# A change to a kernel

A Trainium2 kernel in raw Bass. Each change is traced through the code before it is run; then its result is given, and at the end why.

## The inputs

The reference program's inputs, by name, type and shape:

~~~text
x: float32 [16, 256, 320]
ctx_2048: float32 [16, 256, 512]
fside_S_0: float32 [256]
L0_xattn_Wq: float32 [320, 320]
L0_xattn_Wk: float32 [512, 320]
L0_xattn_Wv: float32 [512, 320]
L0_xattn_Wk_ip: float32 [512, 320]
L0_xattn_Wv_ip: float32 [512, 320]
L0_xattn_Wout: float32 [320, 320]
L0_xattn_bout: float32 [320]
L1_xattn_W_q: float32 [320, 320]
L1_xattn_W_k: float32 [512, 320]
L1_xattn_W_v: float32 [512, 320]
L1_xattn_W_k_ip: float32 [512, 320]
L1_xattn_W_v_ip: float32 [512, 320]
L1_xattn_W_out: float32 [320, 320]
L1_xattn_b_out: float32 [320]
~~~

## The kernel

This version passes the check below. Parts that the changes do not touch are left out, as marked.

~~~python
from contextlib import ExitStack
import concourse.bass as bass
from concourse import mybir
F32 = mybir.dt.float32
F32R = mybir.dt.float32r
I32 = mybir.dt.int32
ALU = mybir.AluOpType
ACT = mybir.ActivationFunctionType
AX = mybir.AxisListType
B, S, C, CD, H, D = 16, 256, 320, 512, 20, 16
T = 256
HG = 4
NGRP = H // HG
SLOT = 32
CK, CC = 112, (0, 112, 208)
TWICE = 3 * CK - C
CO, TWICE_O = (0, 112, 209), 3 * CK - C - 1
MT = [(0, 112), (112, 112), (224, 96)]
OF_GROUP = ((0,), (0, 1), (1,), (1, 2), (2,))
KC = CD // 128
Q_PARTS = (0, 1, 0)
K_PARTS = (0, 0, 1)
KQ, KM = 65, 65
STACKS = 2 * len(Q_PARTS)
LEAD, ROWS = 11, 2
SCALE = float(D) ** -0.5
EPS = 1e-12
ROOT_STEPS, ROOT_SEED = 12, float(0x5f3759df)
NP = 8
S1, G1 = B * H, B * NGRP
T0, T1 = -2 * H, 2 * S1 + 4 * H
NT0, NI0, NV0, TRK0 = 77, T - 77, D + 1, KM + 4
NT, NI, NV, TRK1 = T - 4, 4, D + 6, KM + 2
N2 = NT - 128
NIP = B * NI
NS, NZ = 4, 6
AT0 = dict(q=(-9, -5, -1), k=(-8, -4, 0), spill=(-7, -3, 1), x_in=-22, xts=-14, c_in=-15, cts=-1, tl=2, norm=3, g0=3, tpt=4,
           sem=6, v=(10, 14, 18), xb_in=53, num=44, hst=49, htl=50, om=(64, 67), y=(65, 68), yt=(72, 73), out=69, out_t=74)
AT1 = dict(q=(0, 4, 9), k=(1, 5, 10), spill=(2, 6, 11), x_in=-22, xts=-9, c_in=-15, ctn=-4, cts=-2, v=(6, 8), gr=(12, 13), gl=(13, 14),
           kbd=9, scm=17, vip_in=38, vip=46, cmb=48, rs=((48, 49, 50, 51, 52, 53), (48, 49, 50, 51, 52, 53)), inv=56, f0=60, f2=61, sub=64, tx=65, sum=68, f1=71,
           ptt=72, hst=(74, 76), htl=(75, 77), om=(78, 82), y=(79, 83), out=84, xb_in=66)
NORM, ONCE = -9, -6
ROOTS = tuple(range(2 * H, 2 * H + 32, 4))
FILL0, WV0, WO0 = 4 - H, (-7 - H, -3 - H), -8
WQ_IN, WQ_HI, WQ_LO = S1 - 39, S1 - 35, S1 - 34
WK_IN, WK_HI, WK_LO = S1 - 38, S1 - 33, S1 - 32
WV_IN, WV_HI, WV_LO = S1 - 28, S1 - 24, S1 - 23
WO_IN, WO_HI, WO_LO = S1 + 28, S1 + 32, S1 + 33
MASKS_IN, SMALL, PADS, SEL_IN = S1 - 21, S1 - 19, S1 - 30, S1 - 16
ONES_OF = (S1 - 18, S1 + 2)
def of0(t, off):
    b, r = divmod(t - off, H)
    return b + 1 if r == 0 and 0 <= b + 1 < B else None
def of1(t, off):
    return of0(t - S1, off)
def both(t, off0, off1):
    return [b for b in (of0(t, off0), None if of1(t, off1) is None else B + of1(t, off1)) if b is not None]
def due_group(t, off, lo=0, hi=2 * G1):
    g, r = divmod(t - off, HG)
    return g if r == 0 and lo <= g < hi else None
def stacked(b):
    return 16 * STACKS * b + (16 if b > B else 0)
def mrows(g):
    return 16 * (g // 2 + 1)
class Ring:
    def __init__(self, banks):
        self.banks, self.freed, self.until, self.bank = banks, [None] * len(banks), [T0] * len(banks), {}
    def take(self, key, freed, until, among):
        n = min(range(among), key=lambda i: self.until[i])
        free, self.freed[n], self.until[n] = self.freed[n], freed, until
        self.bank[key] = self.banks[n]
        return self.bank[key], free
def product(e, out, pairs):
    for n, (lhs, rhs) in enumerate(pairs):
        ins = e.matmul(out, lhs, rhs, start=(n == 0), stop=(n == len(pairs) - 1))
    return ins
def product3(e, out, lhs, rhs, cut_l, cut_r, chunks):
    return product(e, out, [(cut_l(lhs[i], c), cut_r(rhs[j], c)) for c in range(chunks) for i, j in ((0, 0), (1, 0), (0, 1))])
def semaphores(nc, ctx, names):
    return {n: ctx.enter_context(nc.semaphore("s_" + n)) for n in names.split()}
def whole(w_dr):
    return w_dr.rearrange("(k p) n -> p k n", p=128)
def build(nc, ctx, a, parts_h, sel_h, rows_h, vall, x1, x1_t, out):
    def tiles(stack):
        def sb(name, shape, dt=F32):
            return stack.enter_context(nc.sbuf_tensor(name, shape, dt))
        def pair(name, shape):
            return sb(name + "H", shape, F32R), sb(name + "L", shape, F32R)
        return sb, pair
    with ExitStack() as raw:
        sb, _ = tiles(raw)
        WQR, WKR, WVR, WOR = ([sb(f"{n}R{i}", [128, k, C]) for i in range(2)] for n, k in (("WQ", 3), ("WK", KC), ("WV", KC), ("WO", 3)))
    sb, pair = tiles(ctx)
    WQ, WK, WV, WO = pair("WQ", [128, 3, C]), pair("WK", [128, KC, C]), pair("WV", [128, KC, C]), pair("WO", [128, 3, C])
    IDENT, MASK, HALF = sb("IDENT", [128, 128]), sb("MASK", [128, 2]), sb("HALF", [128, NIP])
    XT, XTS = sb("XT", [128, 3, S]), pair("XTS", [128, 3, S])
    CT, CTS = sb("CT", [128, KC, T]), pair("CTS", [128, KC, T])
    QKF, PARTS = sb("QKF", [128, 3, 2 * S]), sb("PARTS", [128, 3, 2, 2 * S], F32R)
    QS, KS = sb("QS", [TRK0, H, S], F32R), sb("KS", [TRK0, H, T], F32R)
    MX, MN, NH = sb("MX", [128, 2, 2, 2 * HG]), sb("MN", [128, 2, 2, 4 * HG], F32R), sb("NH", [128, 2, 8 * HG])
    P, PVS = sb("P", [128, NP, 2 * S]), sb("PVS", [128, 2 * S])
    HS, HT, XB = sb("HS", [128, 2, C + 1]), pair("HT", [128, 3, S]), sb("XB", [128, 2, C])
    VB = sb("VB", [128, 2, 2, H, SLOT])
    KIP, RN = sb("KIP", [128, 3, NIP]), sb("RN", [128, 2, NIP])
    ZS = [sb(f"ZS{k}", [128, S]) for k in range(3)]
    with ExitStack() as first:
        sb, pair = tiles(first)
        with ExitStack() as raw:
            WVIR = [raw.enter_context(nc.sbuf_tensor(f"WVIR{i}", [128, KC, C], F32)) for i in range(2)]
        WVI = pair("WVI", [128, KC, C])
        VA, TA, ST = sb("VA", [NT0, 2, H, SLOT]), sb("TA", [128, 2, 2 * S]), sb("ST", [128, 2, 2 * S])
        SN, TMP = sb("SN", [128, 2, 2, NI0]), sb("TMP", [128, 2, 2, NI0])
        G0, TP, TPT, TPM = sb("G0", [NT0, T]), sb("TP", [128, 2, NT0]), sb("TPT", [NT0, S]), sb("TPM", [128, 4, 2])
        ON0 = sb("ON0", [128, 2, 2, 2, H * NV0])
        YT = sb("YT", [128, 3, S])
        R1, IPONE = sb("R1", [128, 2, 2, H]), sb("IPONE", [128, H])
    with ExitStack() as second:
        sb, pair = tiles(second)
        PH, KMASK, KBD = sb("PH", [128, NS, 2 * S], F32R), sb("KMASK", [128, 8, 4]), sb("KBD", [128, 3, 8, 4])
        VMASK, E21 = sb("VMASK", [80, C]), sb("E21", [128, SLOT])
        sb("in_wvi", [128, 32])
        SC, RZ = sb("SC", [128, 3, 2, 80]), sb("RZ", [128, 2, H])
        sb("in_va", [128, 118])
        VIP = sb("VIP", [80, 2, C + 1])
        PM, ZP = sb("PM", [128, 2, 2 * S]), sb("ZP", [128, 2, 2 * S])
        GH, GL = sb("GH", [128, 2, 3, 128], F32R), sb("GL", [128, 2, 3, 128], F32R)
        ZS += [sb(f"ZS{k}", [128, S]) for k in range(3, 5)]
        sb("in_tp", [128, 58])
        ON1, FU, NRM = sb("ON1", [128, 2, 2, H * NV]), sb("FU", [128, 5, 2, 80]), sb("NRM", [128, 4, 2, H])
        PT, FM = sb("PT", [80, S]), sb("FM", [128, 3, 2, H])
    ZS += [PVS[:, S:2 * S]]
    def bank(name):
        return ctx.enter_context(nc.psum_tensor(name, [128, 512], F32))
    NAT = [bank(f"NAT{k}") for k in range(2)]
    TR = [bank(f"TR{k}") for k in range(2)]
    PV = bank("PV")
    ring = Ring([bank(f"MISC{k}") for k in range(2)] + [bank("GP")])
    GP = ring.banks[2]
    def take(key, freed, t, slots=None):
        return ring.take(key, freed, t + (slots or (1.3 if t < S1 else 0.8)), 3 if t < S1 - 2 else 2)
    flat = P[:, :, :].rearrange("p r n -> p (r n)")
    ki_raw, vi_raw = (flat[:, n:n + KC * C].rearrange("p (k n) -> p k n", n=C) for n in (0, KC * C))
    CIP, SQ = (flat[:, n:n + KC * NIP].rearrange("p (k n) -> p k n", n=NIP) for n in (2 * KC * C, 2 * KC * C + KC * NIP))
    ONES, VALL = flat[:, 3072:3200], flat[0:NIP, 3200:3200 + C]
    q = semaphores(nc, ctx, "w_q w_k w_v w_o w_rest sel x_in c_in xn_in spilled0 spilled1 spilled2 stack0 stack1 stack2 stack3 stack4 "
                   "mrow0 mrow1 mxw0 mxw1 store store_t fill clear clear_q w_hi w_lo xt_hi xt_lo ct_hi ct_lo qk qk_f qk_hi qk_lo "
                   "tl tpm texp tp tpt tpts g0 g0s snm sn stm st vm v nat mx nh nm tr sum exp pv pvs ont on "
                   "rec num hs hst ht_hi ht_lo om y yt yts w_cip w_ip once once_s once_q norm rn vall_out "
                   "sel_h clear1 w1_q w1_k w1_v w1_o w1_m w1_hi w1_lo ready pads vfix gr vc gh gl ctn vip_in vip kbd scm sc ph pm gp zp zs "
                   "cmb g0z fill0 nrm fu fexp tx ptt pt")
    FILLS = 6
    block = ctx.enter_context(nc.Block())
    def of_v(b):
        return 3 * min(b, B) + 2 * max(b - B, 0)
    def heads_of(b):
        return ON1[:, b % 2, :, :].rearrange("p a (h s) -> p a h s", s=NV)
    def tr_free(e, s):
        if s >= 2:
            e.wait_ge(q["sum"] if s - 2 < S1 else q["exp"], s - 1)
    def root_step(e, b, n):
        z, y, w = NRM[:, 0, :, :], NRM[:, 1, :, :], NRM[:, 2, :, :]
        if n == 0:
            if b == 0:
                e.wait_ge(q["hs"], B)
                e.wait_ge(q["pv"], G1)
            e.wait_ge(q["on"], G1 + NGRP * (b + 1))
            e.tensor_scalar(z, heads_of(b)[:, :, :, D + 5], 1e-30, None, ALU.max).then_inc(q["nrm"], 1)
# ... lines 168 to 179 left out
    def parts_low(e, b, m):
        mn, w = MT[m][1], S + T if b < B else S + NT
        e.tensor_tensor(PARTS[0:mn, m, 1, 0:w], QKF[0:mn, m, 0:w], PARTS[0:mn, m, 0, 0:w].bitcast(F32), ALU.subtract).then_inc(q["qk_lo"], 1)
    @block.tensor
    def _(e):
        for t in range(T0, T1):
            for off, lo, hi, width in ((HG + 4, 0, G1, 4), (HG + 5, G1, 2 * G1, 2)):
                g = due_group(t, off, lo, hi)
                if g is not None:
                    k, free = take(("on", g), (q["on"], g + 1), t, 0.5)
                    e.wait_ge(*free)
                    e.wait_ge(q["pvs"], g + 1)
                    for i in range(width):
                        ins = e.transpose(k[:, i * 128:(i + 1) * 128], PVS[:, i * 128:(i + 1) * 128], IDENT[:, :])
                    ins.then_inc(q["ont"], 1)
            b = of0(t, AT0["hst"])
            if b is not None:
                for i in range(2):
                    k, free = take(("hst", b, i), (q["ht_lo"], 2 * b + i + 1), t, 1.5 + 0.2 * i)
                    e.wait_ge(*free)
                    if i == 0:
                        e.wait_ge(q["hs"], b + 1)
                    for c, c0 in enumerate(CO):
                        ins = e.transpose(k[0:CK, c * 128:(c + 1) * 128], HS[:, i, c0:c0 + CK], IDENT[:, :])
                    ins.then_inc(q["hst"], 1)
            b = of0(t, AT0["sem"])
# ... lines 206 to 219 left out
            if 0 <= s < 2 * S1:
                b, h = divmod(s, H)
                if s == 0:
                    e.wait_ge(q["w_rest"], 3 * 16)
# ... lines 224 to 322 left out
            for i, off in enumerate(AT1["hst"]):
                b = of1(t, off)
                if b is not None:
                    k, free = take(("hst", B + b, i), (q["ht_lo"], 2 * (B + b) + i + 1), t, 1.4)
# ... lines 327 to 335 left out
            for i in range(2):
                for b in both(t, AT0["om"][i], AT1["om"][i]):
# ... lines 338 to 343 left out
                    e.wait_ge(q["ht_lo"], 2 * b + i + 1)
# ... lines 345 to 384 left out
            if b is not None:
                k, free = take(("tpt", b), (q["tpts"], b + 1), t)
                e.wait_ge(*free)
                if b == 0:
                    e.wait_ge(q["w_rest"], 3 * 16)
# ... lines 390 to 451 left out
    def _(e):
# ... lines 453 to 458 left out
        for t in range(T0, T1):
            g = due_group(t, HG + 4, 0, G1)
            if g is not None:
                b, hg = divmod(g, NGRP)
                if b >= 2 and hg == 0:
                    e.wait_ge(q["hs"], b - 1)
                e.wait_ge(q["ont"], g + 1)
                e.copy(ON0[:, b % 2, :, :, :].rearrange("p v a (h s) -> p (v a) h s", s=NV0)[:, :, HG * hg:HG * hg + HG, :],
                       ring.bank["on", g][:, :].rearrange("p (v h s) -> p v h s", v=4, s=SLOT)[:, :, :, 0:NV0]).then_inc(q["on"], 1)
            g = due_group(t, HG + 5, G1)
            if g is not None:
                b, hg = divmod(g - G1, NGRP)
                if g == G1:
                    e.wait_ge(q["hs"], B)
                if b >= 2 and hg == 0:
                    e.wait_ge(q["tx"], b - 1)
                e.wait_ge(q["ont"], g + 1)
                e.copy(heads_of(b)[:, :, HG * hg:HG * hg + HG, :],
                       ring.bank["on", g][:, 0:256].rearrange("p (v h s) -> p v h s", v=2, s=SLOT)[:, :, :, 0:NV]).then_inc(q["on"], 1)
            b = of0(t, AT0["hst"])
            if b is not None:
                for i in range(2):
                    if b:
                        e.wait_ge(q["om"], 2 * (b - 1) + i + 1)
                    e.wait_ge(q["hst"], 2 * b + i + 1)
                    e.copy(HT[0][0:CK, :, i * 128:(i + 1) * 128],
                           ring.bank["hst", b, i][0:CK, 0:384].rearrange("p (c q) -> p c q", c=3)).then_inc(q["ht_hi"], 1)
            b = of0(t, AT0["sem"])
# ... lines 487 to 512 left out
            for off, lo, hi, width in ((HG + 1, 0, G1, 2 * S), (HG + 3, G1, 2 * G1, S)):
                g = due_group(t, off, lo, hi)
                if g is not None:
                    if g:
                        e.wait_ge(q["ont"], g)
                    e.wait_ge(q["pv"], g + 1)
                    e.copy(PVS[:, 0:width], PV[:, 0:width]).then_inc(q["pvs"], 1)
            for m in range(3):
# ... lines 521 to 540 left out
            if b is not None:
                if b == 0:
                    e.wait_ge(q["store_t"], 48 * B)
                else:
                    e.wait_ge(q["hst"], 2 * (B + b))
                e.wait_ge(q["ptt"], b + 1)
                e.copy(PT[:, :], ring.bank["ptt", b][0:80, 0:S]).then_inc(q["pt"], 1)
            for i in range(2):
                b = of1(t, AT1["hst"][i])
                if b is not None:
                    b += B
                    if b:
                        e.wait_ge(q["om"], 2 * (b - 1) + i + 1)
                    e.wait_ge(q["hst"], 2 * b + i + 1)
                    e.copy(HT[0][0:CK, :, i * 128:(i + 1) * 128],
                           ring.bank["hst", b, i][0:CK, 0:384].rearrange("p (c q) -> p c q", c=3)).then_inc(q["ht_hi"], 1)
# ... lines 557 to 685 left out
    def _(e):
# ... lines 687 to 695 left out
        for t in range(T0, T1):
# ... lines 697 to 700 left out
            for n, off in enumerate(AT1["gl"]):
                b = of1(t, off)
                if b is not None:
# ... lines 704 to 711 left out
                    else:
                        e.tensor_tensor(GL[0:N2, p, 2, 0:N2], k[0:N2, 0:N2], GH[0:N2, p, 2, 0:N2].bitcast(F32), ALU.subtract).then_inc(q["gl"], 1)
            for i in range(2):
                for b in both(t, AT0["htl"], AT1["htl"][i]):
                    if b:
                        e.wait_ge(q["om"], 2 * (b - 1) + i + 1)
                    e.wait_ge(q["ht_hi"], 2 * b + i + 1)
# ... lines 719 to 726 left out
                    e.tensor_tensor(XB[:, i, :], ring.bank["om", b, i][:, 0:C], XB[:, i, :], ALU.add).then_inc(q["y"], 1)
# ... lines 728 to 773 left out
            if b is not None:
                if b == 0:
                    e.wait_ge(q["hs"], B)
                    e.wait_ge(q["pv"], G1)
                else:
                    e.wait_ge(q["tx"], b)
                e.wait_ge(q["on"], G1 + NGRP * (b + 1))
                e.reciprocal(RZ[:, :, :], heads_of(b)[:, :, :, D]).then_inc(q["cmb"], 1)
            F = [FU[:, k, :, :].rearrange("p a (h n) -> p a h n", n=4) for k in range(5)]
            b = of1(t, AT1["inv"])
# ... lines 784 to 788 left out
            if b is not None:
# ... lines 790 to 792 left out
                e.tensor_tensor(F[0], heads_of(b)[:, :, :, D + 1:D + 5], NRM[:, 3, :, :].unsqueeze(3).broadcast_to([128, 2, H, 4]),
                                ALU.mult).then_inc(q["fu"], 1)
            b = of1(t, AT1["f2"])
            if b is not None:
                if b == 0:
                    e.wait_ge(q["store_t"], 48 * B)
# ... lines 799 to 822 left out
            if b is not None:
                e.wait_ge(q["hst"], 2 * (B + b))
# ... lines 825 to 867 left out
            if 0 <= s < S1:
# ... lines 869 to 871 left out
                e.scalar_tensor_tensor(PM[:, s % 2, :], P[:, (S1 + s) % NP, :], 2.0, PH[:, s % NS, :].bitcast(F32), ALU.mult,
                                       ALU.subtract).then_inc(q["pm"], 1)
            b = of0(t, AT0["num"])
            if b is not None:
                if b:
                    e.wait_ge(q["hs"], b)
                e.wait_ge(q["on"], NGRP * (b + 1))
                for v in range(2):
                    e.reciprocal(R1[:, v, :, :], ON0[:, b % 2, v, :, :].rearrange("p a (h s) -> p a h s", s=NV0)[:, :, :, D]).then_inc(q["rec"], 1)
                e.wait_ge(q["rec"], 4 * b + 2)
                for i in range(2):
                    e.tensor_scalar(R1[:, 1, i, :], R1[:, 1, i, :], MASK[:, i:i + 1], None, ALU.mult).then_inc(q["rec"], 1)
# ... lines 884 to 899 left out
            if t == FILL0:
                e.wait_ge(q["fill0"], 2)
                e.memset(VA[:, :, :, D:D + 1], 1.0).then_inc(q["fill"], 1)
                e.wait_ge(q["w_rest"], 3 * 16)
                e.tensor_copy(VB[:, :, 0, :, D], IPONE[:, :].unsqueeze(1).broadcast_to([128, 2, H])).then_inc(q["fill"], 1)
                e.memset(VB[:, :, 1, :, D:D + 1], 1.0).then_inc(q["fill"], 1)
                e.memset(HS[:, :, C:C + 1], 1.0).then_inc(q["fill"], 1)
                e.memset(ONES, 1.0).then_inc(q["fill"], 1)
                e.memset(HALF[:, :], 0.5).then_inc(q["fill"], 1)
            if t == WV0[0]:
                e.wait_ge(q["w_hi"], 2)
# ... lines 911 to 922 left out
                e.tensor_scalar(RN[:, 0, :], RN[:, 1, :], EPS, 2.0, ALU.max, ALU.mult).then_inc(q["rn"], 1)
# ... lines 924 to 939 left out
    def _(e):
# ... lines 941 to 943 left out
        for t in range(T0, T1):
            s = t - 2 - S1
            if 0 <= s < S1:
                if s == 0:
                    e.wait_ge(q["stm"], B)
                if s == NZ - 1:
                    e.wait_ge(q["ont"], G1)
# ... lines 951 to 960 left out
            b = of0(t, AT0["num"])
            if b is not None:
                e.wait_ge(q["rec"], 4 * b + 4)
                for v in range(2):
                    x = ON0[:, b % 2, v, :, :].rearrange("p a (h s) -> p a h s", s=NV0)[:, :, :, 0:D]
                    e.tensor_tensor(x, x, R1[:, v, :, :].unsqueeze(3).broadcast_to([128, 2, H, D]), ALU.mult).then_inc(q["num"], 1)
                o = ON0[:, b % 2, :, :, :].rearrange("p v a (h s) -> p v a h s", s=NV0)
                if b:
                    e.wait_ge(q["hst"], 2 * b)
                e.wait_ge(q["num"], 2 * b + 2)
                e.tensor_tensor(HS[:, :, 0:C].rearrange("p a (h d) -> p a h d", d=D), o[:, 0, :, :, 0:D], o[:, 1, :, :, 0:D],
                                ALU.add).then_inc(q["hs"], 1)
# ... lines 973 to 993 left out
                e.tensor_tensor(SQ, CIP, CIP, ALU.mult).then_inc(q["once_q"], 1)
# ... lines 995 to 998 left out
                    e.tensor_tensor(RN[:, 1, own], RN[:, 0, own], HALF[:, 0:8], ALU.pow).then_inc(q["once_q"], 1)
# ... lines 1000 to 1031 left out
    def _(e):
        def load_x(b):
            for c, c0 in enumerate(CC):
                src = a["x_t"][b, c0:c0 + CK, :] if b < B else x1_t[b - B, c0:c0 + CK, :]
                e.dma_start(XT[0:CK, c, :], src).then_inc(q["x_in"], 16)
        def load_ctx(b):
            e.dma_start(CT[:, :, :], a["ctx_t"][b % B].rearrange("(k q) t -> q k t", q=128)).then_inc(q["c_in"], 16)
        def load_rows(dst, w, sem):
            for c, c0 in enumerate(CC):
                e.dma_start(dst[TWICE * (c // 2):CK, c, :], w[c0 + TWICE * (c // 2):c0 + CK, :]).then_inc(sem, 16)
        def load_out(dst, w, bias, sem):
            for c, c0 in enumerate(CC):
                e.dma_start(dst[TWICE_O * (c // 2):CK - c // 2, c, :], w[c0 + TWICE * (c // 2):c0 + CK, :]).then_inc(sem, 16)
            e.dma_start(dst[CK - 1:CK, 2, :], bias).then_inc(sem, 16)
        def spill(b, m):
            m0, mn = MT[m]
            e.wait_ge(q["qk_lo"], 3 * b + m + 1)
            for i in range(2):
                e.dma_start(parts_h[b % 2, i, :, m0:m0 + mn, :].rearrange("j r t -> r j t"),
                            PARTS[0:mn, m, :, i * S:(i + 1) * S].bitcast(F32)).then_inc(q[f"spilled{m}"], 16)
        def stack(b, hg):
            h0, h1 = HG * hg, HG * hg + HG
            for r in range(len(Q_PARTS)):
                for i, dst, parts in ((0, QS, Q_PARTS), (1, KS, K_PARTS)):
                    e.dma_start(dst[16 * r:16 * r + 16, h0:h1, :].bitcast(F32),
                                parts_h[b % 2, i, parts[r], D * h0:D * h1, :].rearrange("(h d) t -> d h t", d=D)).then_inc(q[f"stack{hg}"], 16)
# ... lines 1058 to 1063 left out
        e.dma_start(MASK[:, :], a["mask"]).then_inc(q["w_rest"], 16)
        e.dma_start(IPONE[:, :], a["ip_rows"]).then_inc(q["w_rest"], 16)
        e.dma_start(sel_h[0:4, :], a["sel0"]).then_inc(q["sel_h"], 16)
        e.dma_start(sel_h[4:6, :], a["sel1"]).then_inc(q["sel_h"], 16)
        e.dma_start(WVR[1][:, :, :], whole(a["L0_xattn_Wv"])).then_inc(q["w_v"], 16)
        e.dma_start(WVIR[1][:, :, :], whole(a["L0_xattn_Wv_ip"])).then_inc(q["w_v"], 16)
# ... lines 1070 to 1079 left out
        for t in range(T0, T1):
# ... lines 1081 to 1095 left out
            if g is not None:
# ... lines 1097 to 1102 left out
                if b == B:
                    e.dma_start(KS[KM:TRK1, HG * hg:HG * hg + HG, :].bitcast(F32),
                                sel_h[4:6, :].unsqueeze(1).broadcast_to([2, HG, T])).then_inc(q[f"stack{hg}"], 16)
            for m in range(3):
                for b in both(t, AT0["spill"][m], AT1["spill"][m]):
# ... lines 1108 to 1115 left out
            if b is not None:
                if b < 2:
                    e.wait_ge(q["ready"], 4)
                if b:
                    e.wait_ge(q["vip"], b)
                if b >= 2:
                    e.wait_ge(q["hst"], 2 * (B + b - 1))
# ... lines 1123 to 1185 left out
        for hg in range(NGRP):
            e.wait_ge(q[f"stack{hg}"], stacked(2 * B))
def program(nc, a, out):
    x1 = nc.dram_tensor("x1", (B, S, C), F32, kind="Internal").ap()
    x1_t = nc.dram_tensor("x1_t", (B, C, S), F32, kind="Internal").ap()
    parts = nc.dram_tensor("qk_parts", (2, 2, 2, C, S), F32, kind="Internal").ap()
    sel = nc.dram_tensor("row_sel", (6, T), F32, kind="Internal").ap()
    rows = nc.dram_tensor("max_rows", (2, 32, 128), F32, kind="Internal").ap()
    vall = nc.dram_tensor("v_ip", (B * 4, C), F32, kind="Internal").ap()
    with ExitStack() as ctx:
        build(nc, ctx, a, parts, sel, rows, vall, x1, x1_t, out)
def kernel(**inputs):
    import numpy as np
    import concourse.bacc as _bacc
    from concourse.bass_utils import run_bass_kernel_spmd as _run
    arr = {k: np.ascontiguousarray(v) for k, v in inputs.items()}
    ctx2048 = arr.pop("ctx_2048")
    arr["x_t"] = np.ascontiguousarray(arr["x"].transpose(0, 2, 1))
    arr["ctx_t"] = np.ascontiguousarray(ctx2048.transpose(0, 2, 1))
    arr["ctx_ip_t"] = np.ascontiguousarray(ctx2048[:, -4:, :].transpose(2, 0, 1).reshape(CD, B * 4))
    arr["bias0"] = np.ascontiguousarray(arr.pop("L0_xattn_bout").reshape(1, C))
    arr["bias1"] = np.ascontiguousarray(arr.pop("L1_xattn_b_out").reshape(1, C))
    arr["ident"] = np.eye(128, dtype=np.float32)
    for n, nt in ((0, 77), (1, T - 4)):
        s = np.zeros((2, 2 - n, T), np.float32)
        s[:, 0, :nt] = 1
        if n == 0:
            s[:, 1, nt:] = 1
        arr[f"sel{n}"] = s.reshape(-1, T)
    arr["ip_rows"] = np.repeat((np.arange(128) >= 77).astype(np.float32)[:, None], H, axis=1)
    arr["mask"] = np.ascontiguousarray(arr.pop("fside_S_0").reshape(2, 128).T)
    arr["kmask"] = np.ascontiguousarray(np.repeat((np.arange(128)[:, None] // D == np.arange(8)[None, :])
                                                  .astype(np.float32)[:, :, None], 4, axis=2))
    arr["vmask"] = (np.arange(80)[:, None] // 4 == np.arange(C)[None, :] // D).astype(np.float32)
    nc = _bacc.Bacc("TRN2", target_bir_lowering=False, num_devices=1)
    arrays, args = {}, {}
    for name, v in arr.items():
        arrays[f"in_{name}"] = v
        args[name] = nc.dram_tensor(f"in_{name}", v.shape, mybir.dt.from_np(v.dtype), kind="ExternalInput").ap()
    out = nc.dram_tensor("out_0", (B, S, C), F32, kind="ExternalOutput").ap()
    program(nc, args, out)
    r = _run(nc, [arrays], core_ids=[0])
    return r.results[0]["out_0"]
~~~

## The check

Each version is built for the chip and then run in the instruction-level simulator with its race detector on. The run must end, and the outputs must be finite and agree with the reference within bounds. A version can fail by a data race, a semaphore race, a deadlock, NaN or inf, wrong values, a read of memory that it has not written, or a refusal by the build. The simulator fills memory that was never written with NaN and refuses most reads of bytes that still belong to an earlier tile.

## Change 1, to the kernel above

~~~diff
--- before.py
+++ after.py
@@ -35,7 +35,7 @@
 NIP = B * NI
 NS, NZ = 4, 6
 AT0 = dict(q=(-9, -5, -1), k=(-8, -4, 0), spill=(-7, -3, 1), x_in=-22, xts=-14, c_in=-15, cts=-1, tl=2, norm=3, g0=3, tpt=4,
-           sem=6, v=(10, 14, 18), xb_in=53, num=44, hst=49, htl=50, om=(64, 67), y=(65, 68), yt=(72, 73), out=69, out_t=74)
+           sem=6, v=(10, 14, 18), xb_in=53, pv_out=HG + 2, sum_in=46, rec=48, rs_out=50, rows_in=(52, 54, 56), mul=(54, 56, 58), hi=(55, 57, 59), lo=(56, 58, 60), om=(64, 67), y=(65, 68), yt=(72, 73), out=69, out_t=74)
 AT1 = dict(q=(0, 4, 9), k=(1, 5, 10), spill=(2, 6, 11), x_in=-22, xts=-9, c_in=-15, ctn=-4, cts=-2, v=(6, 8), gr=(12, 13), gl=(13, 14),
            kbd=9, scm=17, vip_in=38, vip=46, cmb=48, rs=((48, 49, 50, 51, 52, 53), (48, 49, 50, 51, 52, 53)), inv=56, f0=60, f2=61, sub=64, tx=65, sum=68, f1=71,
            ptt=72, hst=(74, 76), htl=(75, 77), om=(78, 82), y=(79, 83), out=84, xb_in=66)
@@ -80,7 +80,7 @@
     return {n: ctx.enter_context(nc.semaphore("s_" + n)) for n in names.split()}
 def whole(w_dr):
     return w_dr.rearrange("(k p) n -> p k n", p=128)
-def build(nc, ctx, a, parts_h, sel_h, rows_h, vall, x1, x1_t, out):
+def build(nc, ctx, a, parts_h, sel_h, rows_h, vall, pv_h, sums_h, x1, x1_t, out):
     def tiles(stack):
         def sb(name, shape, dt=F32):
             return stack.enter_context(nc.sbuf_tensor(name, shape, dt))
@@ -92,7 +92,7 @@
         WQR, WKR, WVR, WOR = ([sb(f"{n}R{i}", [128, k, C]) for i in range(2)] for n, k in (("WQ", 3), ("WK", KC), ("WV", KC), ("WO", 3)))
     sb, pair = tiles(ctx)
     WQ, WK, WV, WO = pair("WQ", [128, 3, C]), pair("WK", [128, KC, C]), pair("WV", [128, KC, C]), pair("WO", [128, 3, C])
-    IDENT, MASK, HALF = sb("IDENT", [128, 128]), sb("MASK", [128, 2]), sb("HALF", [128, NIP])
+    IDENT, MASK, HALF = sb("IDENT", [128, 128]), sb("MASK", [128, 2]), sb("HALF", [128, 8])
     XT, XTS = sb("XT", [128, 3, S]), pair("XTS", [128, 3, S])
     CT, CTS = sb("CT", [128, KC, T]), pair("CTS", [128, KC, T])
     QKF, PARTS = sb("QKF", [128, 3, 2 * S]), sb("PARTS", [128, 3, 2, 2 * S], F32R)
@@ -108,12 +108,17 @@
         with ExitStack() as raw:
             WVIR = [raw.enter_context(nc.sbuf_tensor(f"WVIR{i}", [128, KC, C], F32)) for i in range(2)]
         WVI = pair("WVI", [128, KC, C])
-        VA, TA, ST = sb("VA", [NT0, 2, H, SLOT]), sb("TA", [128, 2, 2 * S]), sb("ST", [128, 2, 2 * S])
+        VA = sb("VA", [NT0, 2, H, SLOT])
+        sb("in_sc", [128, 264])
+        SUMS, MASKR, IPONE = sb("SUMS", [80, 2, 128]), sb("MASKR", [80, 128]), sb("IPONE", [128, H])
+        sb("in_vip", [128, 356])
+        ST = sb("ST", [128, 2, 2 * S])
         SN, TMP = sb("SN", [128, 2, 2, NI0]), sb("TMP", [128, 2, 2, NI0])
         G0, TP, TPT, TPM = sb("G0", [NT0, T]), sb("TP", [128, 2, NT0]), sb("TPT", [NT0, S]), sb("TPM", [128, 4, 2])
-        ON0 = sb("ON0", [128, 2, 2, 2, H * NV0])
-        YT = sb("YT", [128, 3, S])
-        R1, IPONE = sb("R1", [128, 2, 2, H]), sb("IPONE", [128, H])
+        sb("in_gl", [128, 70])
+        TA = sb("TA", [128, 2, 2 * S])
+        sb("in_on1", [128, 704])
+        OT, RB, YT = sb("OT", [CK, 2, 2 * S]), sb("RB", [CK, 2, 2 * S]), sb("YT", [128, 3, S])
     with ExitStack() as second:
         sb, pair = tiles(second)
         PH, KMASK, KBD = sb("PH", [128, NS, 2 * S], F32R), sb("KMASK", [128, 8, 4]), sb("KBD", [128, 3, 8, 4])
@@ -126,7 +131,7 @@
         GH, GL = sb("GH", [128, 2, 3, 128], F32R), sb("GL", [128, 2, 3, 128], F32R)
         ZS += [sb(f"ZS{k}", [128, S]) for k in range(3, 5)]
         sb("in_tp", [128, 58])
-        ON1, FU, NRM = sb("ON1", [128, 2, 2, H * NV]), sb("FU", [128, 5, 2, 80]), sb("NRM", [128, 4, 2, H])
+        ON1, NRM, FU = sb("ON1", [128, 2, 2, H * NV]), sb("NRM", [128, 4, 2, H]), sb("FU", [128, 5, 2, 80])
         PT, FM = sb("PT", [80, S]), sb("FM", [128, 3, 2, H])
     ZS += [PVS[:, S:2 * S]]
     def bank(name):
@@ -145,13 +150,15 @@
     q = semaphores(nc, ctx, "w_q w_k w_v w_o w_rest sel x_in c_in xn_in spilled0 spilled1 spilled2 stack0 stack1 stack2 stack3 stack4 "
                    "mrow0 mrow1 mxw0 mxw1 store store_t fill clear clear_q w_hi w_lo xt_hi xt_lo ct_hi ct_lo qk qk_f qk_hi qk_lo "
                    "tl tpm texp tp tpt tpts g0 g0s snm sn stm st vm v nat mx nh nm tr sum exp pv pvs ont on "
-                   "rec num hs hst ht_hi ht_lo om y yt yts w_cip w_ip once once_s once_q norm rn vall_out "
+                   "rec pv_out sum_in rs_out rows_in0 rows_in1 num hst ht_hi ht_lo om y yt yts w_cip w_ip once once_s once_q norm rn vall_out "
                    "sel_h clear1 w1_q w1_k w1_v w1_o w1_m w1_hi w1_lo ready pads vfix gr vc gh gl ctn vip_in vip kbd scm sc ph pm gp zp zs "
                    "cmb g0z fill0 nrm fu fexp tx ptt pt")
-    FILLS = 6
+    FILLS, PV_OUTS = 8, HG * 16
     block = ctx.enter_context(nc.Block())
     def of_v(b):
         return 3 * min(b, B) + 2 * max(b - B, 0)
+    def of_ht(b, i):
+        return 3 * b + 3 if b < B else 3 * B + 2 * (b - B) + i + 1
     def heads_of(b):
         return ON1[:, b % 2, :, :].rearrange("p a (h s) -> p a h s", s=NV)
     def tr_free(e, s):
@@ -161,9 +168,9 @@
         z, y, w = NRM[:, 0, :, :], NRM[:, 1, :, :], NRM[:, 2, :, :]
         if n == 0:
             if b == 0:
-                e.wait_ge(q["hs"], B)
+                e.wait_ge(q["ht_lo"], 3 * B)
                 e.wait_ge(q["pv"], G1)
-            e.wait_ge(q["on"], G1 + NGRP * (b + 1))
+            e.wait_ge(q["on"], NGRP * (b + 1))
             e.tensor_scalar(z, heads_of(b)[:, :, :, D + 5], 1e-30, None, ALU.max).then_inc(q["nrm"], 1)
             return
         e.wait_ge(q["nrm"], ROOT_STEPS * b + n)
@@ -183,25 +190,14 @@
     @block.tensor
     def _(e):
         for t in range(T0, T1):
-            for off, lo, hi, width in ((HG + 4, 0, G1, 4), (HG + 5, G1, 2 * G1, 2)):
-                g = due_group(t, off, lo, hi)
-                if g is not None:
-                    k, free = take(("on", g), (q["on"], g + 1), t, 0.5)
-                    e.wait_ge(*free)
-                    e.wait_ge(q["pvs"], g + 1)
-                    for i in range(width):
-                        ins = e.transpose(k[:, i * 128:(i + 1) * 128], PVS[:, i * 128:(i + 1) * 128], IDENT[:, :])
-                    ins.then_inc(q["ont"], 1)
-            b = of0(t, AT0["hst"])
-            if b is not None:
+            g = due_group(t, HG + 5, G1)
+            if g is not None:
+                k, free = take(("on", g), (q["on"], g - G1 + 1), t, 0.5)
+                e.wait_ge(*free)
+                e.wait_ge(q["pvs"], g + 1)
                 for i in range(2):
-                    k, free = take(("hst", b, i), (q["ht_lo"], 2 * b + i + 1), t, 1.5 + 0.2 * i)
-                    e.wait_ge(*free)
-                    if i == 0:
-                        e.wait_ge(q["hs"], b + 1)
-                    for c, c0 in enumerate(CO):
-                        ins = e.transpose(k[0:CK, c * 128:(c + 1) * 128], HS[:, i, c0:c0 + CK], IDENT[:, :])
-                    ins.then_inc(q["hst"], 1)
+                    ins = e.transpose(k[:, i * 128:(i + 1) * 128], PVS[:, i * 128:(i + 1) * 128], IDENT[:, :])
+                ins.then_inc(q["ont"], 1)
             b = of0(t, AT0["sem"])
             if b is not None:
                 k, free = take(("sn", b), (q["sn"], b + 1), t, 0.6)
@@ -220,7 +216,7 @@
             if 0 <= s < 2 * S1:
                 b, h = divmod(s, H)
                 if s == 0:
-                    e.wait_ge(q["w_rest"], 3 * 16)
+                    e.wait_ge(q["w_rest"], 4 * 16)
                     e.wait_ge(q["clear"], 3)
                     e.wait_ge(q["clear_q"], 1)
                 if h % HG == 0:
@@ -323,7 +319,7 @@
             for i, off in enumerate(AT1["hst"]):
                 b = of1(t, off)
                 if b is not None:
-                    k, free = take(("hst", B + b, i), (q["ht_lo"], 2 * (B + b) + i + 1), t, 1.4)
+                    k, free = take(("hst", B + b, i), (q["ht_lo"], of_ht(B + b, i)), t, 1.4)
                     e.wait_ge(*free)
                     if i == 0:
                         e.wait_ge(q["tx"], b + 1)
@@ -341,7 +337,7 @@
                         e.wait_ge(q["w_lo"], 4)
                     if i == 0 and b == B:
                         e.wait_ge(q["w1_lo"], 4)
-                    e.wait_ge(q["ht_lo"], 2 * b + i + 1)
+                    e.wait_ge(q["ht_lo"], of_ht(b, i))
                     product3(e, k[:, 0:C], HT, WO, lambda x, c: x[0:CK, c, i * 128:(i + 1) * 128],
                              lambda w, c: w[0:CK, c, :], 3).then_inc(q["om"], 1)
             for i, off in enumerate(AT0["yt"]):
@@ -386,7 +382,7 @@
                 k, free = take(("tpt", b), (q["tpts"], b + 1), t)
                 e.wait_ge(*free)
                 if b == 0:
-                    e.wait_ge(q["w_rest"], 3 * 16)
+                    e.wait_ge(q["w_rest"], 4 * 16)
                 e.wait_ge(q["tp"], b + 1)
                 for i in range(2):
                     ins = e.transpose(k[0:NT0, i * 128:(i + 1) * 128], TP[:, i, :], IDENT[:, :])
@@ -457,32 +453,27 @@
         for c in range(3):
             e.copy(XTS[0][0:CK, c, :], XT[0:CK, c, :]).then_inc(q["xt_hi"], 1)
         for t in range(T0, T1):
-            g = due_group(t, HG + 4, 0, G1)
-            if g is not None:
-                b, hg = divmod(g, NGRP)
-                if b >= 2 and hg == 0:
-                    e.wait_ge(q["hs"], b - 1)
-                e.wait_ge(q["ont"], g + 1)
-                e.copy(ON0[:, b % 2, :, :, :].rearrange("p v a (h s) -> p (v a) h s", s=NV0)[:, :, HG * hg:HG * hg + HG, :],
-                       ring.bank["on", g][:, :].rearrange("p (v h s) -> p v h s", v=4, s=SLOT)[:, :, :, 0:NV0]).then_inc(q["on"], 1)
             g = due_group(t, HG + 5, G1)
             if g is not None:
                 b, hg = divmod(g - G1, NGRP)
-                if g == G1:
-                    e.wait_ge(q["hs"], B)
+                if b == 0 and hg == NGRP - 2:
+                    e.wait_ge(q["ht_lo"], 3 * B)
                 if b >= 2 and hg == 0:
                     e.wait_ge(q["tx"], b - 1)
-                e.wait_ge(q["ont"], g + 1)
+                e.wait_ge(q["ont"], g - G1 + 1)
                 e.copy(heads_of(b)[:, :, HG * hg:HG * hg + HG, :],
                        ring.bank["on", g][:, 0:256].rearrange("p (v h s) -> p v h s", v=2, s=SLOT)[:, :, :, 0:NV]).then_inc(q["on"], 1)
-            b = of0(t, AT0["hst"])
-            if b is not None:
-                for i in range(2):
-                    if b:
-                        e.wait_ge(q["om"], 2 * (b - 1) + i + 1)
-                    e.wait_ge(q["hst"], 2 * b + i + 1)
-                    e.copy(HT[0][0:CK, :, i * 128:(i + 1) * 128],
-                           ring.bank["hst", b, i][0:CK, 0:384].rearrange("p (c q) -> p c q", c=3)).then_inc(q["ht_hi"], 1)
+            for c, off in enumerate(AT0["hi"]):
+                b = of0(t, off)
+                if b is not None:
+                    n, w = 3 * b + c, CK - c // 2
+                    if c == 0:
+                        if b:
+                            e.wait_ge(q["om"], 2 * b)
+                        else:
+                            e.wait_ge(q["fill"], FILLS)
+                    e.wait_ge(q["num"], 2 * n + 2)
+                    e.copy(HT[0][0:w, c, :], OT[0:w, n % 2, 0:S]).then_inc(q["ht_hi"], 1)
             b = of0(t, AT0["sem"])
             if b is not None:
                 if b >= 2:
@@ -513,8 +504,10 @@
             for off, lo, hi, width in ((HG + 1, 0, G1, 2 * S), (HG + 3, G1, 2 * G1, S)):
                 g = due_group(t, off, lo, hi)
                 if g is not None:
-                    if g:
-                        e.wait_ge(q["ont"], g)
+                    if 0 < g <= G1:
+                        e.wait_ge(q["pv_out"], PV_OUTS * g)
+                    elif g:
+                        e.wait_ge(q["ont"], g - G1)
                     e.wait_ge(q["pv"], g + 1)
                     e.copy(PVS[:, 0:width], PV[:, 0:width]).then_inc(q["pvs"], 1)
             for m in range(3):
@@ -542,18 +535,16 @@
                 if b == 0:
                     e.wait_ge(q["store_t"], 48 * B)
                 else:
-                    e.wait_ge(q["hst"], 2 * (B + b))
+                    e.wait_ge(q["hst"], 2 * b)
                 e.wait_ge(q["ptt"], b + 1)
                 e.copy(PT[:, :], ring.bank["ptt", b][0:80, 0:S]).then_inc(q["pt"], 1)
             for i in range(2):
                 b = of1(t, AT1["hst"][i])
                 if b is not None:
-                    b += B
-                    if b:
-                        e.wait_ge(q["om"], 2 * (b - 1) + i + 1)
+                    e.wait_ge(q["om"], 2 * (B + b - 1) + i + 1)
                     e.wait_ge(q["hst"], 2 * b + i + 1)
                     e.copy(HT[0][0:CK, :, i * 128:(i + 1) * 128],
-                           ring.bank["hst", b, i][0:CK, 0:384].rearrange("p (c q) -> p c q", c=3)).then_inc(q["ht_hi"], 1)
+                           ring.bank["hst", B + b, i][0:CK, 0:384].rearrange("p (c q) -> p c q", c=3)).then_inc(q["ht_hi"], 1)
             for i, off in enumerate(AT0["yt"]):
                 b = of0(t, off)
                 if b is not None:
@@ -711,11 +702,20 @@
                                                ALU.subtract).then_inc(q["gl"], 1)
                     else:
                         e.tensor_tensor(GL[0:N2, p, 2, 0:N2], k[0:N2, 0:N2], GH[0:N2, p, 2, 0:N2].bitcast(F32), ALU.subtract).then_inc(q["gl"], 1)
+            for c, off in enumerate(AT0["lo"]):
+                b = of0(t, off)
+                if b is not None:
+                    n, w = 3 * b + c, CK - c // 2
+                    if b and c == 0:
+                        e.wait_ge(q["om"], 2 * b)
+                    e.wait_ge(q["ht_hi"], n + 1)
+                    e.tensor_tensor(HT[1][0:w, c, :], OT[0:w, n % 2, 0:S], HT[0][0:w, c, :].bitcast(F32), ALU.subtract).then_inc(q["ht_lo"], 1)
             for i in range(2):
-                for b in both(t, AT0["htl"], AT1["htl"][i]):
-                    if b:
-                        e.wait_ge(q["om"], 2 * (b - 1) + i + 1)
-                    e.wait_ge(q["ht_hi"], 2 * b + i + 1)
+                b = of1(t, AT1["htl"][i])
+                if b is not None:
+                    b += B
+                    e.wait_ge(q["om"], 2 * (b - 1) + i + 1)
+                    e.wait_ge(q["ht_hi"], of_ht(b, i))
                     e.tensor_tensor(HT[1][0:CK, :, i * 128:(i + 1) * 128],
                                     ring.bank["hst", b, i][0:CK, 0:384].rearrange("p (c q) -> p c q", c=3),
                                     HT[0][0:CK, :, i * 128:(i + 1) * 128].bitcast(F32), ALU.subtract).then_inc(q["ht_lo"], 1)
@@ -773,11 +773,10 @@
             b = of1(t, AT1["cmb"])
             if b is not None:
                 if b == 0:
-                    e.wait_ge(q["hs"], B)
                     e.wait_ge(q["pv"], G1)
                 else:
                     e.wait_ge(q["tx"], b)
-                e.wait_ge(q["on"], G1 + NGRP * (b + 1))
+                e.wait_ge(q["on"], NGRP * (b + 1))
                 e.reciprocal(RZ[:, :, :], heads_of(b)[:, :, :, D]).then_inc(q["cmb"], 1)
             F = [FU[:, k, :, :].rearrange("p a (h n) -> p a h n", n=4) for k in range(5)]
             b = of1(t, AT1["inv"])
@@ -790,12 +789,12 @@
                 e.wait_ge(q["cmb"], 2 * b + 2)
                 if b:
                     e.wait_ge(q["ptt"], b)
+                else:
+                    e.wait_ge(q["store_t"], 48 * B)
                 e.tensor_tensor(F[0], heads_of(b)[:, :, :, D + 1:D + 5], NRM[:, 3, :, :].unsqueeze(3).broadcast_to([128, 2, H, 4]),
                                 ALU.mult).then_inc(q["fu"], 1)
             b = of1(t, AT1["f2"])
             if b is not None:
-                if b == 0:
-                    e.wait_ge(q["store_t"], 48 * B)
                 e.wait_ge(q["sc"], b + 1)
                 e.wait_ge(q["fu"], 8 * b + 1)
                 e.tensor_tensor(FU[:, 2, :, :], FU[:, 0, :, :], SC[:, b % 3, :, :], ALU.add).then_inc(q["fu"], 1)
@@ -821,7 +820,8 @@
                                            ALU.mult, ALU.mult).then_inc(q["fu"], 1)
             b = of1(t, AT1["tx"])
             if b is not None:
-                e.wait_ge(q["hst"], 2 * (B + b))
+                if b:
+                    e.wait_ge(q["hst"], 2 * b)
                 e.tensor_tensor(HS[:, :, 0:C].rearrange("p a (h d) -> p a h d", d=D), heads_of(b)[:, :, :, 0:D],
                                 RZ[:, :, :].unsqueeze(3).broadcast_to([128, 2, H, D]), ALU.mult).then_inc(q["tx"], 1)
             b = of1(t, AT1["kbd"])
@@ -871,16 +871,16 @@
                 e.wait_ge(q["ph"], s + 1)
                 e.scalar_tensor_tensor(PM[:, s % 2, :], P[:, (S1 + s) % NP, :], 2.0, PH[:, s % NS, :].bitcast(F32), ALU.mult,
                                        ALU.subtract).then_inc(q["pm"], 1)
-            b = of0(t, AT0["num"])
-            if b is not None:
-                if b:
-                    e.wait_ge(q["hs"], b)
-                e.wait_ge(q["on"], NGRP * (b + 1))
-                for v in range(2):
-                    e.reciprocal(R1[:, v, :, :], ON0[:, b % 2, v, :, :].rearrange("p a (h s) -> p a h s", s=NV0)[:, :, :, D]).then_inc(q["rec"], 1)
-                e.wait_ge(q["rec"], 4 * b + 2)
-                for i in range(2):
-                    e.tensor_scalar(R1[:, 1, i, :], R1[:, 1, i, :], MASK[:, i:i + 1], None, ALU.mult).then_inc(q["rec"], 1)
+            b = of0(t, AT0["rec"])
+            if b is not None:
+                if b == 0:
+                    e.wait_ge(q["w_rest"], 4 * 16)
+                e.wait_ge(q["sum_in"], 16 * (b + 1))
+                if b:
+                    e.wait_ge(q["rs_out"], 16 * b)
+                e.reciprocal(SUMS[:, 1, :], SUMS[:, 0, :]).then_inc(q["rec"], 1)
+                e.wait_ge(q["rec"], 2 * b + 1)
+                e.tensor_tensor(SUMS[:, 1, :], SUMS[:, 1, :], MASKR[:, :], ALU.mult).then_inc(q["rec"], 1)
             b = of0(t, AT0["tl"])
             if b is not None:
                 lg = ring.bank["tl", b][:, 0:2 * NT0].rearrange("p (a t) -> p a t", a=2)
@@ -900,10 +900,12 @@
             if t == FILL0:
                 e.wait_ge(q["fill0"], 2)
                 e.memset(VA[:, :, :, D:D + 1], 1.0).then_inc(q["fill"], 1)
-                e.wait_ge(q["w_rest"], 3 * 16)
+                e.wait_ge(q["w_rest"], 4 * 16)
                 e.tensor_copy(VB[:, :, 0, :, D], IPONE[:, :].unsqueeze(1).broadcast_to([128, 2, H])).then_inc(q["fill"], 1)
                 e.memset(VB[:, :, 1, :, D:D + 1], 1.0).then_inc(q["fill"], 1)
                 e.memset(HS[:, :, C:C + 1], 1.0).then_inc(q["fill"], 1)
+                e.memset(HT[0][96:CK, 2, :].bitcast(F32), 1.0).then_inc(q["fill"], 1)
+                e.memset(HT[1][96:CK, 2, :].bitcast(F32), 0.0).then_inc(q["fill"], 1)
                 e.memset(ONES, 1.0).then_inc(q["fill"], 1)
                 e.memset(HALF[:, :], 0.5).then_inc(q["fill"], 1)
             if t == WV0[0]:
@@ -947,7 +949,7 @@
                 if s == 0:
                     e.wait_ge(q["stm"], B)
                 if s == NZ - 1:
-                    e.wait_ge(q["ont"], G1)
+                    e.wait_ge(q["pv_out"], PV_OUTS * G1)
                 if s >= NZ:
                     e.wait_ge(q["pv"], G1 + (s - NZ) // HG + 1)
                 e.wait_ge(q["zp"], s + 1)
@@ -958,18 +960,15 @@
                         continue
                     e.wait_ge(q["qk_hi"], 3 * b + m + 1)
                     parts_low(e, b, m)
-            b = of0(t, AT0["num"])
-            if b is not None:
-                e.wait_ge(q["rec"], 4 * b + 4)
-                for v in range(2):
-                    x = ON0[:, b % 2, v, :, :].rearrange("p a (h s) -> p a h s", s=NV0)[:, :, :, 0:D]
-                    e.tensor_tensor(x, x, R1[:, v, :, :].unsqueeze(3).broadcast_to([128, 2, H, D]), ALU.mult).then_inc(q["num"], 1)
-                o = ON0[:, b % 2, :, :, :].rearrange("p v a (h s) -> p v a h s", s=NV0)
-                if b:
-                    e.wait_ge(q["hst"], 2 * b)
-                e.wait_ge(q["num"], 2 * b + 2)
-                e.tensor_tensor(HS[:, :, 0:C].rearrange("p a (h d) -> p a h d", d=D), o[:, 0, :, :, 0:D], o[:, 1, :, :, 0:D],
-                                ALU.add).then_inc(q["hs"], 1)
+            for c, off in enumerate(AT0["mul"]):
+                b = of0(t, off)
+                if b is not None:
+                    n, w = 3 * b + c, CK - c // 2
+                    o = OT[0:w, n % 2, :]
+                    e.wait_ge(q[f"rows_in{n % 2}"], 32 * (n // 2 + 1))
+                    e.tensor_tensor(o, o, RB[0:w, n % 2, :], ALU.mult).then_inc(q["num"], 1)
+                    e.wait_ge(q["num"], 2 * n + 1)
+                    e.tensor_tensor(o[:, 0:S], o[:, 0:S], o[:, S:2 * S], ALU.add).then_inc(q["num"], 1)
             for c in range(3):
                 for b in both(t, AT0["xts"] + c, AT1["xts"] + c):
                     if b == 0:
@@ -1063,6 +1062,7 @@
         e.dma_start(IDENT[:, :], a["ident"]).then_inc(q["w_rest"], 16)
         e.dma_start(MASK[:, :], a["mask"]).then_inc(q["w_rest"], 16)
         e.dma_start(IPONE[:, :], a["ip_rows"]).then_inc(q["w_rest"], 16)
+        e.dma_start(MASKR[:, :], a["mask_rows"]).then_inc(q["w_rest"], 16)
         e.dma_start(sel_h[0:4, :], a["sel0"]).then_inc(q["sel_h"], 16)
         e.dma_start(sel_h[4:6, :], a["sel1"]).then_inc(q["sel_h"], 16)
         e.dma_start(WVR[1][:, :, :], whole(a["L0_xattn_Wv"])).then_inc(q["w_v"], 16)
@@ -1103,6 +1103,36 @@
                 if b == B:
                     e.dma_start(KS[KM:TRK1, HG * hg:HG * hg + HG, :].bitcast(F32),
                                 sel_h[4:6, :].unsqueeze(1).broadcast_to([2, HG, T])).then_inc(q[f"stack{hg}"], 16)
+            g = due_group(t, AT0["pv_out"], 0, G1)
+            if g is not None:
+                b, hg = divmod(g, NGRP)
+                if b >= 2 and hg == 0:
+                    e.wait_ge(q["ht_lo"], 3 * (b - 1))
+                e.wait_ge(q["pvs"], g + 1)
+                for j in range(HG):
+                    e.dma_start(pv_h[b % 2, HG * hg + j], PVS[SLOT * j:SLOT * j + D + 1, :]).then_inc(q["pv_out"], 16)
+            b = of0(t, AT0["sum_in"])
+            if b is not None:
+                e.wait_ge(q["pv_out"], PV_OUTS * NGRP * (b + 1))
+                if b:
+                    e.wait_ge(q["rec"], 2 * b)
+                e.dma_start(SUMS[:, 0, :], pv_h[b % 2, :, D, :].rearrange("h (k n) -> h k n", k=4)).then_inc(q["sum_in"], 16)
+            b = of0(t, AT0["rs_out"])
+            if b is not None:
+                e.wait_ge(q["rec"], 2 * b + 2)
+                e.dma_start(sums_h[b % 2], SUMS[:, 1, :]).then_inc(q["rs_out"], 16)
+            for c, off in enumerate(AT0["rows_in"]):
+                b = of0(t, off)
+                if b is not None:
+                    n, h0, h1, p0 = 3 * b + c, (0, 7, 14)[c], (7, 14, H)[c], (0, 0, TWICE_O)[c]
+                    rows = D * (h1 - h0)
+                    if n >= 2:
+                        e.wait_ge(q["ht_lo"], n - 1)
+                    if c == 0:
+                        e.wait_ge(q["rs_out"], 16 * (b + 1))
+                    e.dma_start(OT[p0:p0 + rows, n % 2, :], pv_h[b % 2, h0:h1, 0:D, :]).then_inc(q[f"rows_in{n % 2}"], 16)
+                    e.dma_start(RB[p0:p0 + rows, n % 2, :], sums_h[b % 2, 4 * h0:4 * h1, :].rearrange("(h k) n -> h (k n)", k=4).unsqueeze(1)
+                                .broadcast_to([h1 - h0, D, 2 * S])).then_inc(q[f"rows_in{n % 2}"], 16)
             for m in range(3):
                 for b in both(t, AT0["spill"][m], AT1["spill"][m]):
                     if b >= 2:
@@ -1116,10 +1146,11 @@
             if b is not None:
                 if b < 2:
                     e.wait_ge(q["ready"], 4)
+                    e.wait_ge(q["rs_out"], 16 * B)
                 if b:
                     e.wait_ge(q["vip"], b)
                 if b >= 2:
-                    e.wait_ge(q["hst"], 2 * (B + b - 1))
+                    e.wait_ge(q["hst"], 2 * (b - 1))
                 e.dma_start(VIP[:, b % 2, 0:C], vall[NI * b:NI * b + NI, :].unsqueeze(0).broadcast_to([H, NI, C])).then_inc(q["vip_in"], 16)
             b = of0(t, AT0["xb_in"])
             if b is not None:
@@ -1192,8 +1223,10 @@
     sel = nc.dram_tensor("row_sel", (6, T), F32, kind="Internal").ap()
     rows = nc.dram_tensor("max_rows", (2, 32, 128), F32, kind="Internal").ap()
     vall = nc.dram_tensor("v_ip", (B * 4, C), F32, kind="Internal").ap()
+    pv = nc.dram_tensor("head_rows", (2, H, D + 1, 2 * S), F32, kind="Internal").ap()
+    sums = nc.dram_tensor("head_sums", (2, 4 * H, 128), F32, kind="Internal").ap()
     with ExitStack() as ctx:
-        build(nc, ctx, a, parts, sel, rows, vall, x1, x1_t, out)
+        build(nc, ctx, a, parts, sel, rows, vall, pv, sums, x1, x1_t, out)
 def kernel(**inputs):
     import numpy as np
     import concourse.bacc as _bacc
@@ -1213,6 +1246,7 @@
             s[:, 1, nt:] = 1
         arr[f"sel{n}"] = s.reshape(-1, T)
     arr["ip_rows"] = np.repeat((np.arange(128) >= 77).astype(np.float32)[:, None], H, axis=1)
+    arr["mask_rows"] = np.ascontiguousarray(np.tile(np.concatenate([np.ones((2, 128), np.float32), arr["fside_S_0"].reshape(2, 128)]), (H, 1)))
     arr["mask"] = np.ascontiguousarray(arr.pop("fside_S_0").reshape(2, 128).T)
     arr["kmask"] = np.ascontiguousarray(np.repeat((np.arange(128)[:, None] // D == np.arange(8)[None, :])
                                                   .astype(np.float32)[:, :, None], 4, axis=2))
~~~

### Trace

**1. Hunks in order.**
- AT0: drops num, hst and htl; adds pv_out, sum_in, rec, rs_out, rows_in, mul, hi, lo.
- HALF: [128, NIP] to [128, 8].
- First region: TA moved; pads in_sc, in_vip, in_gl, in_on1 added; SUMS, MASKR, OT, RB added; IPONE moved; ON0 and R1 dropped.
- Second region: NRM and FU swapped.
- Semaphores: hs dropped; pv_out, sum_in, rs_out, rows_in0/1 added. FILLS is 8, PV_OUTS is 64.
- Tensor: layer 0 on and hst transposes removed; on counts lose G1; ht_lo counts go through of_ht.
- Scalar: ON0 copies removed; OT to HT[0] copies added; PVS waits change.
- Vector: lo subtracts, the SUMS reciprocal and mask, two HT memsets.
- Pool: multiply and add on OT.
- Sync: PVS to pv_h, pv_h to SUMS, SUMS to sums_h, both to OT and RB; VIP load gains an rs_out wait.
- Host and program: mask_rows, head_rows, head_sums.

**2. Timing.** `of0` returns `b + 1` at `t = off + H*b`, so batch b runs at off + 20(b-1). Batch 15 has sum_in at t = 326, rec at 328, rs_out at 330, rows_in at 332/334/336, mul at 334/336/338, hi at 335/337/339 and lo at 336/338/340. `due_group` has no such shift: layer 0 group g goes out at t = 4g+6, and g = 79 at 322.

**3. Does the new scalar wait deadlock?** `if b == 0 and hg == NGRP - 2: e.wait_ge(q["ht_lo"], 3 * B)` applies to g = 83, at t = 341. Its own last hi copy was issued at 339, and the vector's lo at 340. Nothing earlier in the scalar stream blocks them, so the printed lines form no cycle here.

**4. PVS and pv_out counts.** The copy for g waits for `PV_OUTS * g`. The DMAs for g wait for `pvs >= g + 1`. Group 0 adds 64, and group 1's copy waits for 64. The copy at g = 80 waits for 64*80 = 5120, the full count. Two groups are never in flight together on this semaphore, so a wait cannot be met by early increments of a later group.

**5. pv_h reuse.** Group b >= 2, hg = 0 waits for ht_lo 3(b-1), that is, every lo of batch b-2. Those follow num, rows_in, rs_out, rec and sum_in of that batch. For b = 2 the value is 3. Closed.

**6. OT, RB and row layout.** Piece n reuses slot n%2 after ht_lo >= n-1, and n = 2 waits for 1. Piece c = 2 loads 6*16 = 96 rows at partitions 15..110, with w = 111. Partitions 0..14 still hold data written by an earlier 112-row piece (n = 0 for n = 2), so they are not unwritten. `load_out` puts weight rows at 15..110 and the bias at 111. Row 111 of HT is 1 in HT[0] and 0 in HT[1] from memsets starting at partition 96. The clearing of WO's partitions 0..14 is left out. For n = 0 the rows_in semaphore reaches 32 and Pool waits for 32.

**7. Fill count.** VA, VB copy, VB memset, HS, HT[0], HT[1], ONES and HALF make 8, equal to FILLS. The printed pow reads HALF[:, 0:8], which fits.

**8. Mask.** (ones, ones, S0, S1) tiled 20 times gives 80 rows. SUMS has rows (h, k) with k = 0..3 over 512 columns, so k = 2, 3 are variant 1. `arr["mask_rows"]` is built before the pop. Correct.

**9. Space in bytes.** Permanent tiles: weights 35840; IDENT, MASK and HALF 552; XT and XTS 9216; CT and CTS 12288; QKF and PARTS 18432; QS and KS 40960; MX, MN and NH 640; P 16384; PVS 2048; HS 2568; HT 6144; XB 2560; VB 10240; KIP and RN 1280; ZS 3072. Sum: 162224. The first region's sizes sum to 50432, for a total of 212656. The Trainium skill's SBUF page gives 224 KiB less 16 KiB of scratch, about 212992. It fits, with little to spare.

**10. Overlay of the two regions, offsets from their common base.** First: WVI 0..10240, VA ..15360, in_sc ..16416, SUMS 16416..17440, MASKR 17440..17952, IPONE ..18032, in_vip 18048..19472, ST 19488..23584. Second: PH 8192, KMASK 128, KBD 384, VMASK 1280, E21 128, in_wvi 128, ending at 10240. Then SC 1920, RZ 160, in_va 472 and VIP 2568 (from 12800) end at 15368. PM takes 15392..19488 and ZP ..23584.

So SUMS, MASKR and IPONE lie under PM, not under VIP. PM[0] is 15392..17440 and covers all of SUMS; PM[1] is 17440..19488 and covers MASKR.

**11. Is SUMS finished when PM begins?** PM is written by `e.scalar_tensor_tensor(PM[:, s % 2, :], P[:, (S1 + s) % NP, :], ...)`. The definition of s and three lines before it are left out. The printed consumers place it: Pool's layer 1 loop starts with s = t-2-S1, t = 322, and the scalar copies the first layer 1 PV group at t = 327. P has only eight slots. PM writes therefore begin around t = 321..322, while batch 15's SUMS work is at 326..330 and batch 14's is at 306..310.

**12. Does anything order them?** The DMA `e.dma_start(SUMS[:, 0, :], ...)` for b = 15 waits for pv_out 64*80 and rec 30. The rec 30 increment is on the vector before PM starts, so it says nothing about later PM writes. The vector waits for `sum_in` 256 only at t = 328. Between those points it writes PM[0] over the DMA's destination.

After rec, `e.dma_start(sums_h[b % 2], SUMS[:, 1, :])` reads 16928..17440 while the vector goes on to the next even s. A wait on rs_out 16*16 would be needed before PM. The semaphore is new and the left-out lines are unchanged, so they cannot name it. The vector's only rs_out wait is `16 * b`, at most 240. Of the waits for rs_out 256, `e.wait_ge(q["rs_out"], 16 * B)` before the VIP load guards other bytes, and the one before the rows_in loads is on sync too. The ht_lo 48 waits come too late.

**13. Values.** MASKR is loaded once and read by `e.tensor_tensor(SUMS[:, 1, :], SUMS[:, 1, :], MASKR[:, :], ALU.mult)` at t = 328. PM[1], at odd s, has by then replaced it on that timing, so batch 15 would also be scaled by probabilities. This depends on the same overlap.

**14. Other overlays.** ON1 32032..39072 lies over TA 32352..36448 and ends before OT at 39264. NRM 39072..39712 reaches OT, and `root_step` waits for ht_lo 3B. FU, PT and FM lie over OT and RB and come later. None of these shows a fault; TA's readers are left out.

**15. Weighing.** The DMA write and DMA read of SUMS for the last batch are unordered with the vector's PM writes to the same bytes. The wrong mask follows from the same fault. The race is expected to be reported first.

Verdict before the run: it fails with a data race (chance of passing: 6 in 100).

### Result

The version failed with a data race.

~~~text
RaceCondition: Single-core race (core 0)
WRITE(SUMS) without proper synchronization with prior op WRITE(PM) which is DVE instruction #2406, but this WRITE is only synchronized with DVE instructions through #2396. The current op is SDMA packets on HWDGE queue of SP (qSPDynamicHW) engines 0,1,2,3,4,5,6,7,8,9 (#1407 on engine 0).
Prior Instruction I-23360 : DVE TensorScalarPtr wait:S[s_ph]>=5 out=[dt.float32@PM_set:[[1024, 128], [1, 512]]] in=[dt.float32@P_set+2048:[[4096, 128], [1, 512]], 2, dt.float32@PH_set:[[2048, 128], [1, 512]]] op0=AluOpType.mult reverse0=False op1=AluOpType.subtract reverse1=False apply_transpose=False is_tensor_scalar_addr=False is_scalar_tensor_tensor=True is_tensor_tensor_scan=False negate_second_output=False  update:S[s_pm]++1
Current Instruction I-32395 :  SP DMACopy wait:S[s_rec]>=30 out=[dt.float32@SUMS_set:[[256, 80], [1, 1], [1, 128]]] in=[dt.float32@head_rows_set+182272:[[8704, 20], [128, 4], [1, 128]]] queue=qSPDynamicHW mode=Copy oob_is_err=True cce_op=AluOpType.bypass single_packet=False ant_dge_precooked=False  update:S[s_sum_in]+=16
~~~

## Trying a fix

Steps 10 to 13 found this fault. The message gives the current write of SUMS to the SP DMACopy waiting for s_rec >= 30, and the prior write of PM to DVE instruction #2406, with DVE known only through #2396. A wait before PM would deadlock on the vector's own later rec, so SUMS and MASKR need other bytes.

~~~diff
--- before.py
+++ after.py
@@ -110,6 +110,6 @@
         WVI = pair("WVI", [128, KC, C])
         VA = sb("VA", [NT0, 2, H, SLOT])
-        sb("in_sc", [128, 264])
-        SUMS, MASKR, IPONE = sb("SUMS", [80, 2, 128]), sb("MASKR", [80, 128]), sb("IPONE", [128, H])
+        sb("in_sc", [128, 648])
+        IPONE = sb("IPONE", [128, H])
         sb("in_vip", [128, 356])
         ST = sb("ST", [128, 2, 2 * S])
@@ -118,5 +118,6 @@
         sb("in_gl", [128, 70])
         TA = sb("TA", [128, 2, 2 * S])
-        sb("in_on1", [128, 704])
+        SUMS, MASKR = sb("SUMS", [80, 2, 128]), sb("MASKR", [80, 128])
+        sb("in_on1", [128, 320])
         OT, RB, YT = sb("OT", [CK, 2, 2 * S]), sb("RB", [CK, 2, 2 * S]), sb("YT", [128, 3, S])
     with ExitStack() as second:
~~~

SUMS and MASKR now take 36448..37984, inside ON1's second slot, first written at g = 85. The scalar waits for ht_lo 48 at g = 83, which follows num, rows_in, rs_out and both rec steps of batch 15. The pads keep every other offset and the total. The remaining risk is a second race that this one hid, most likely TA under ON1's first slot, whose readers are left out. Chance of passing: 82 in 100.

The patched version passed the check.

The run confirms the new places: the race is gone and none shows up behind it, the feared one on TA under ON1's first slot included; the patched version was not run on a chip. The patch cures the fault with no added wait, because the printed `ht_lo` wait at g = 83 already precedes ON1's second slot. It gives up no part of the change.

## Why change 1 failed

The rule comes from the message: the later writer must be synchronized with the earlier one. The Trainium skill's overview says the same, calling unsynced access by independent engines a real hazard.

Before the change TA lay under PM, and no DMA of the layer 0 normalisation wrote there. Its reciprocals went to R1, far from PM.

A chip would be harmed (not run): DMA and vector share live bytes, and on the trace's timing PM also overwrites MASKR before batch 15 reads it.

The trace in hindsight. Steps 10 to 12 decided it and hold: the byte overlay of SUMS and PM, then the missing wait for `rs_out` 256 before PM.

The start of PM at "around t = 321..322" rested on left-out lines and was inferred from printed consumers. The message names a PM write, at s = 4 by its wait `s_ph` >= 5, as prior to the load and unordered with it. Batch 15's reciprocal waits for that load's `sum_in`, so the vector had begun writing PM before that reciprocal.

The second fault of step 13, MASKR under `PM[:, 1, :]` before the read at t = 328, is gone from the patched version too. There MASKR takes 37472..37984, within ON1's second slot alone. The `ht_lo` wait at g = 83 covers its last read as well.

To carry over. When a change overlays an early-phase buffer on a late-phase one, compute both byte ranges. Then check that every last access of the old buffer, by a DMA or by an engine, is ordered before the new one's first write to the shared bytes, by a direct wait (or, for an engine's own earlier accesses, an explicit drain) or through a chain of waits such as `ht_lo` here.
